# Rescheduling the row-max transpose, its evacuation and the waits around them in the shared attention-output PSUM bank

A Trainium2 kernel in raw Bass, reviewed for correctness before it was run.

## The reference

~~~python
import numpy as np
import jax
import jax.numpy as jnp
def _softmax(x, axis=-1):
    return jax.nn.softmax(x, axis=axis)
def _gelu(x):
    return jax.nn.gelu(x, approximate=True)
def _silu(x):
    return jax.nn.silu(x)
def _sigmoid(x):
    return jax.nn.sigmoid(x)
def _layernorm(x, axis=-1, eps=1e-05):
    m = jnp.mean(x, axis=axis, keepdims=True)
    v = jnp.var(x, axis=axis, keepdims=True)
    return (x - m) / jnp.sqrt(v + eps)
def _scatter_add(tgt, idx, src, axis=0):
    return tgt.at[idx].add(src)
def _segment_sum(src, seg, n):
    return jax.ops.segment_sum(src, seg, n)
kernel_name = 'mk_flamingo_gated_d1_seqx_r4_c88f54'
def setup_inputs(seed: int=0):
    np.random.seed(seed)
    _w = jnp.asarray
    def _rec_inputs():
        import jax
        import jax.numpy as jnp
        _rk = jax.random.key(seed)
        x = -0.0005207 + 1.001 * jax.random.normal(jax.random.fold_in(_rk, 1), (32, 112, 256), jnp.float32)
        _lenS = 112 - jax.random.randint(jax.random.fold_in(_rk, 7), (32,), 0, max(1, 112 // 4) + 1, jnp.int32)
        _lenS2 = 375 - jax.random.randint(jax.random.fold_in(_rk, 8), (32,), 0, max(1, 375 // 4) + 1, jnp.int32)
        _ctx_1024P = jax.random.normal(jax.random.fold_in(_rk, 11), (32, 16, 256), jnp.float32)
        _ctx_1024c = jax.random.dirichlet(jax.random.fold_in(_rk, 511), 0.3 * jnp.ones((16,), jnp.float32), (32, 375))
        _ctx_1024t = jnp.einsum('bsk,bkd->bsd', _ctx_1024c, _ctx_1024P)
        _ctx_1024t = _ctx_1024t * jax.lax.rsqrt(jnp.mean(jnp.square(_ctx_1024t)) + 1e-12) * 0.953939
        ctx_1024 = -0.000514642 + 1.00011 * (_ctx_1024t + 0.3 * jax.random.normal(jax.random.fold_in(_rk, 611), (32, 375, 256), jnp.float32))
        _g = jax.random.normal(jax.random.fold_in(_rk, 9001), (2, 1), jnp.float32)
        _g = jnp.sign(_g) * jnp.maximum(jnp.abs(_g), 1.0) + (_g == 0) * 1.0
        g_xattn = _g[0]
        g_ffn = _g[1]
        return (x, ctx_1024, g_xattn, g_ffn)
    x, ctx_1024, g_xattn, g_ffn = _rec_inputs()
    def _L0_xattn_setup():
        import jax, jax.numpy as jnp
        import numpy as np
        import math
        B, S, D, H = (1, 512, 256, 16)
        DK = D // H
        DH = 64
        LOG_T_MIN = math.log(0.1)
        LOG_T_MAX = math.log(10.0)
        def _linear(x, W, b):
            return x @ W.T + b
        key = jax.random.key(seed)
        ks = jax.random.split(key, 20)
        p = 0.02
        return {'query': jax.random.normal(ks[0], (B, S, D), jnp.float32), 'key': jax.random.normal(ks[1], (B, S, D), jnp.float32), 'value': jax.random.normal(ks[2], (B, S, D), jnp.float32), 'Wq': jax.random.normal(ks[3], (D, D), jnp.float32) * p, 'bq': jax.random.normal(ks[4], (D,), jnp.float32) * p, 'Wk': jax.random.normal(ks[5], (D, D), jnp.float32) * p, 'bk': jax.random.normal(ks[6], (D,), jnp.float32) * p, 'Wv': jax.random.normal(ks[7], (D, D), jnp.float32) * p, 'bv': jax.random.normal(ks[8], (D,), jnp.float32) * p, 'Wo': jax.random.normal(ks[9], (D, D), jnp.float32) * p, 'bo': jax.random.normal(ks[10], (D,), jnp.float32) * p, 'w1': jax.random.normal(ks[11], (DH, 3), jnp.float32) * 0.3, 'b1': jax.random.normal(ks[12], (DH,), jnp.float32) * 0.1, 'w2': jax.random.normal(ks[13], (DH, DH), jnp.float32) * 0.1, 'b2': jax.random.normal(ks[14], (DH,), jnp.float32) * 0.1, 'w3': jax.random.normal(ks[15], (1, DH), jnp.float32) * 0.1, 'b3': jnp.full((1,), (LOG_T_MIN + LOG_T_MAX) / 2, jnp.float32)}
    _L0_xattn_all = _L0_xattn_setup()
    _L0_xattn_in = {k: v for k, v in _L0_xattn_all.items() if k in ('Wq', 'bq', 'Wk', 'bk', 'Wv', 'bv', 'Wo', 'bo', 'w1', 'b1', 'w2', 'b2', 'w3', 'b3')}
    del _L0_xattn_all
    def _L0_ffn_setup():
        import jax, jax.numpy as jnp
        import numpy as np
        HIDDEN = 256
        INNER = 1024
        def _weight_quant(w):
            scale = 1.0 / jnp.clip(jnp.mean(jnp.abs(w)), 1e-05)
            wq = jnp.clip(jnp.round(w * scale), -1.0, 1.0) / scale
            return w + jax.lax.stop_gradient(wq - w)
        def _act_quant(x):
            scale = 127.0 / jnp.clip(jnp.max(jnp.abs(x), axis=-1, keepdims=True), 1e-05)
            xq = jnp.clip(jnp.round(x * scale), -128.0, 127.0) / scale
            return x + jax.lax.stop_gradient(xq - x)
        def _bitlinear(x, w):
            return jnp.einsum('bsi,oi->bso', _act_quant(x), _weight_quant(w))
        key = jax.random.key(seed)
        k0, k1, k2, k3 = jax.random.split(key, 4)
        x = jax.random.normal(k0, (4, 512, HIDDEN), dtype=jnp.float32)
        w_gate = jax.random.normal(k1, (INNER, HIDDEN), dtype=jnp.float32) / np.sqrt(HIDDEN)
        w_up = jax.random.normal(k2, (INNER, HIDDEN), dtype=jnp.float32) / np.sqrt(HIDDEN)
        w_down = jax.random.normal(k3, (HIDDEN, INNER), dtype=jnp.float32) / np.sqrt(INNER)
        return {'x': x, 'w_gate': w_gate, 'w_up': w_up, 'w_down': w_down}
    _L0_ffn_all = _L0_ffn_setup()
    _L0_ffn_in = {k: v for k, v in _L0_ffn_all.items() if k in ('w_gate', 'w_up', 'w_down')}
    del _L0_ffn_all
    return {'x': x, 'ctx_1024': ctx_1024, 'g_xattn': g_xattn, 'g_ffn': g_ffn, 'L0_xattn_Wq': _L0_xattn_in['Wq'], 'L0_xattn_bq': _L0_xattn_in['bq'], 'L0_xattn_Wk': _L0_xattn_in['Wk'], 'L0_xattn_bk': _L0_xattn_in['bk'], 'L0_xattn_Wv': _L0_xattn_in['Wv'], 'L0_xattn_bv': _L0_xattn_in['bv'], 'L0_xattn_Wo': _L0_xattn_in['Wo'], 'L0_xattn_bo': _L0_xattn_in['bo'], 'L0_xattn_w1': _L0_xattn_in['w1'], 'L0_xattn_b1': _L0_xattn_in['b1'], 'L0_xattn_w2': _L0_xattn_in['w2'], 'L0_xattn_b2': _L0_xattn_in['b2'], 'L0_xattn_w3': _L0_xattn_in['w3'], 'L0_xattn_b3': _L0_xattn_in['b3'], 'L0_ffn_w_gate': _L0_ffn_in['w_gate'], 'L0_ffn_w_up': _L0_ffn_in['w_up'], 'L0_ffn_w_down': _L0_ffn_in['w_down']}
def reference(x, ctx_1024, g_xattn, g_ffn, L0_xattn_Wq, L0_xattn_bq, L0_xattn_Wk, L0_xattn_bk, L0_xattn_Wv, L0_xattn_bv, L0_xattn_Wo, L0_xattn_bo, L0_xattn_w1, L0_xattn_b1, L0_xattn_w2, L0_xattn_b2, L0_xattn_w3, L0_xattn_b3, L0_ffn_w_gate, L0_ffn_w_up, L0_ffn_w_down):
    import jax
    import jax.numpy as jnp
    def _L0_xattn_ref(query, key, value, Wq, bq, Wk, bk, Wv, bv, Wo, bo, w1, b1, w2, b2, w3, b3):
        import jax, jax.numpy as jnp
        import numpy as np
        import math
        B, S, D, H = (1, 512, 256, 16)
        DK = D // H
        DH = 64
        LOG_T_MIN = math.log(0.1)
        LOG_T_MAX = math.log(10.0)
        def _linear(x, W, b):
            return x @ W.T + b
        b, sq, d = query.shape
        sk = key.shape[1]
        h, dk = (H, DK)
        Q = _linear(query, Wq, bq).reshape(b, sq, h, dk).transpose(0, 2, 1, 3)
        K = _linear(key, Wk, bk).reshape(b, sk, h, dk).transpose(0, 2, 1, 3)
        V = _linear(value, Wv, bv).reshape(b, sk, h, dk).transpose(0, 2, 1, 3)
        qk = jnp.einsum('bhqd,bhkd->bhqk', Q, K)
        scores = qk / math.sqrt(dk)
        mean_sim = scores.mean(axis=(-2, -1))
        max_sim = scores.max(axis=-1).mean(axis=-1)
        probs = jax.nn.softmax(scores, axis=-1)
        entropy_proxy = jnp.var(probs, axis=-1, ddof=1).mean(axis=-1)
        feats = jnp.stack([mean_sim, max_sim, entropy_proxy], axis=-1)
        hidden = jax.nn.gelu(_linear(feats, w1, b1), approximate=False)
        hidden = jax.nn.gelu(_linear(hidden, w2, b2), approximate=False)
        log_t = jnp.clip(_linear(hidden, w3, b3), LOG_T_MIN, LOG_T_MAX)
        t = jnp.exp(log_t)[..., None]
        attn_scores = qk / (2.0 * t)
        attn = jax.nn.softmax(attn_scores, axis=-1)
        attn = jnp.nan_to_num(attn, nan=0.0)
        out = jnp.einsum('bhqk,bhkd->bhqd', attn, V)
        out = out.transpose(0, 2, 1, 3).reshape(b, sq, d)
        return _linear(out, Wo, bo)
    def _L0_ffn_ref(x, w_gate, w_up, w_down):
        import jax, jax.numpy as jnp
        import numpy as np
        HIDDEN = 256
        INNER = 1024
        def _weight_quant(w):
            scale = 1.0 / jnp.clip(jnp.mean(jnp.abs(w)), 1e-05)
            wq = jnp.clip(jnp.round(w * scale), -1.0, 1.0) / scale
            return w + jax.lax.stop_gradient(wq - w)
        def _act_quant(x):
            scale = 127.0 / jnp.clip(jnp.max(jnp.abs(x), axis=-1, keepdims=True), 1e-05)
            xq = jnp.clip(jnp.round(x * scale), -128.0, 127.0) / scale
            return x + jax.lax.stop_gradient(xq - x)
        def _bitlinear(x, w):
            return jnp.einsum('bsi,oi->bso', _act_quant(x), _weight_quant(w))
        gate = jax.nn.silu(_bitlinear(x, w_gate))
        up = _bitlinear(x, w_up)
        return _bitlinear(gate * up, w_down)
    x = x + jnp.tanh(g_xattn[0]) * _L0_xattn_ref(_layernorm(x, axis=-1), ctx_1024, ctx_1024, L0_xattn_Wq, L0_xattn_bq, L0_xattn_Wk, L0_xattn_bk, L0_xattn_Wv, L0_xattn_bv, L0_xattn_Wo, L0_xattn_bo, L0_xattn_w1, L0_xattn_b1, L0_xattn_w2, L0_xattn_b2, L0_xattn_w3, L0_xattn_b3)
    x = x + jnp.tanh(g_ffn[0]) * _L0_ffn_ref(_layernorm(x, axis=-1), L0_ffn_w_gate, L0_ffn_w_up, L0_ffn_w_down)
    return x
_drawn_inputs = setup_inputs
def setup_inputs(seed=0):
    import zlib
    import numpy as np
    out = dict(_drawn_inputs(seed))
    spreads = {}
    factors = {'L0_xattn_Wq': 8.0,
     'L0_xattn_bq': 8.0,
     'L0_xattn_Wk': 8.0,
     'L0_xattn_bk': 8.0,
     'L0_xattn_bv': 8.0,
     'L0_xattn_bo': 3.462,
     'L0_xattn_w1': 8.0,
     'L0_xattn_b1': 8.0,
     'L0_xattn_w2': 8.0,
     'L0_xattn_b2': 8.0,
     'L0_xattn_w3': 8.0}
    for name, (base, spread) in spreads.items():
        noise = np.random.default_rng([zlib.crc32(name.encode()), seed]).standard_normal(out[name].shape)
        drawn = base * np.exp(spread * noise) if base else spread * noise
        out[name] = jnp.asarray(drawn.astype(out[name].dtype))
    for name, factor in factors.items():
        out[name] = (out[name] * factor).astype(out[name].dtype)
    return out
~~~

## The kernel before

This version failed with a data race:

~~~text
PsumBankConflict: PSUM bank conflict (core 0): PE WRITE(p_o) and the earlier Activation READ(p_o) both use PSUM bank 6, partitions 0-31, and nothing orders them: the earlier instruction is Activation instruction #134 and engine PE is only synchronized with Activation instructions through #129. Two engines may not access one 2048-byte PSUM bank within the same 32-partition quadrant at the same time, reads included and whether or not their bytes overlap (here partitions 0-47 on Activation and 0-31 on PE): the bank is one single-ported RAM per partition and the hardware does not arbitrate. On trn2 the NEFF runs to completion and NRT reports TRAINIUM_NC_ERROR_TYPE_PSUM_COLLISION (NRT_EXEC_COMPLETED_WITH_ERR, code 1004), a colliding read can return corrupted data and a colliding Activation or DVE write is mostly dropped; measured for every pairing of a PE write, an Activation read or write and a DVE read or write in one block, clean across quadrants and across banks. Order the two with a semaphore wait, or put them on different banks. (neuron-cc's scheduler fences such pairs, in a pass concourse does not run; Tile serializes the accesses to each PSUM bank.)
Prior Instruction I-6914 : ACT TensorCopy wait:S[s_m_rows]>=48 out=[dt.bfloat16@nmt_set:[[112, 48], [1, 112]]] in=[dt.bfloat16@p_o_set+896:[[1024, 48], [1, 112]]]  update:S[s_m_copied]++1
[cut]
~~~

Parts that the change does not touch are left out, as marked.

~~~python
import math
from contextlib import ExitStack
import concourse.bass as bass
from concourse import mybir
F32 = mybir.dt.float32
BF16 = mybir.dt.bfloat16
ALU = mybir.AluOpType
ACT = mybir.ActivationFunctionType
AX = mybir.AxisListType
B, SQ, SK, D = 32, 112, 375, 256
H, DK = 16, 16
P = 128
C = D // P
HG = P // DK
KC = 3
KR = P
KEYS = [min(KR, SK - c * KR) for c in range(KC)]
SKP = KC * KR
VW = 32
F = 1024
FC = F // P
DH = 64
LOG_T_MIN, LOG_T_MAX = math.log(0.1), math.log(10.0)
EPS = 1e-5
ROUND = 1.5 * 2.0 ** 23
FLT_MAX = 3.4028234663852886e38
TWO_ONES = 1.0 + 0x3F80 / 2.0 ** 23
PARTS = 3
K_STACK = [0, 1, 2, 0, 1, 0]
STACK = len(K_STACK) * DK
MROW = STACK
SLOTS = 8
RING = 4
KRING = 6
CRING = 6
VRING = 3
SRING = 8
K_AHEAD = 2
Q_AHEAD = 2
V_LAG = 2
BACK = 26
O_LAG = 4
P_LAG = 5
LN_GROUPS = [(0, 1), (1, 4), (4, 10)]
HOMED = 4
LN2 = math.log(2.0)
TILES = B * SQ // P
GROUP = 2
EARLY_TILES = 22
EARLY_GROUPS = EARLY_TILES // GROUP
HRING, XRING, T_LAG, Y_LAG, YRING = 4, 8, 2, 5, 4
ON_DVE = 6
XSC_MIN = 1e-5 * math.sqrt(EPS)
GROUPS = TILES // GROUP
TAIL = SLOTS * B + 2
def gated_block(nc, x_d, ctx_d, cst, out_d):
    qbounce = nc.dram_tensor("qbounce", (KRING, PARTS, DK * H, SQ), BF16).ap()
    x2_d = nc.dram_tensor("x2_dram", (B, SQ, D), F32).ap()
# ... lines 59 to 61 left out
    with es:
        def sb(name, shape, dt=F32):
            return es.enter_context(nc.sbuf_tensor(name, shape, dt))
        def ps(name, shape, dt=F32):
            return es.enter_context(nc.psum_tensor(name, shape, dt))
        def sem(name):
            return es.enter_context(nc.semaphore(name))
# ... lines 69 to 74 left out
        gx, tg, ln2 = sb("gx_sb", [P, 1]), sb("tg_sb", [P, 1]), sb("ln2_sb", [P, 1])
        ident, identb = sb("ident_sb", [P, P]), sb("identb_sb", [P, P], BF16)
        hmask = sb("hmask_sb", [P, HG])
        st1, mv = sb("st1", [SQ, B, 6]), sb("mv", [SQ, B, 2])
# ... lines 79 to 90 left out
        nm = sb("nm", [SQ, RING, H])
        nmp, nmr, nmt = sb("nmp", [SQ, PARTS, H], BF16), sb("nmr", [SQ, H]), sb("nmt", [PARTS * H, SQ], BF16)
        ex = sb("ex", [P, 4, SK])
        stats = sb("stats", [SQ, RING, H, 6])
# ... lines 95 to 105 left out
        LN_REST = LN_GROUPS[-1][1]
        PAIRS = (B - LN_REST) // 2
# ... lines 108 to 111 left out
        FW = D * F // P
# ... lines 113 to 151 left out
        RIDE, RIDE_H, RIDE_G = SK, H // 4 * SQ, H // 4 * SQ + 2 * H
        ride = [p_s[i][:, :, RIDE:RIDE + SQ] for i in range(2)]
        o_acc = p_o[:, 0:H // 4 * SQ].rearrange("p (g q) -> p g q", q=SQ)
        t_m = p_o.ap().bitcast(BF16)[0:PARTS * H, 2 * RIDE_H:2 * RIDE_H + SQ]
        t_h1 = p_o[0:DH, RIDE_H:RIDE_H + 2 * H]
        t_h2 = p_o[0:DH, RIDE_G:RIDE_G + 2 * H]
        t_h3 = p_o[:, RIDE_H:RIDE_H + 2 * H]
        OT_AT, XT_AT = 2, 0
        V_AT = {6: (0, V_LAG), 7: (1, V_LAG), 0: (2, V_LAG + 1)}
        V_COPY_AT = {7: (0, V_LAG), 0: (1, V_LAG + 1), 1: (2, V_LAG + 1)}
# ... lines 162 to 181 left out
        s_ctx = [sem(f"s_ctx{i}") for i in range(CRING)]
        s_pre, s_ln, s_lnq = sem("s_setup_dve"), sem("s_ln_dve"), sem("s_ln_sqrt")
        s_prp, s_pra = sem("s_setup_pool"), sem("s_setup_act")
        s_xn, s_xt, s_xtc = sem("s_xn"), sem("s_xt"), sem("s_xt_copied")
# ... lines 186 to 191 left out
        s_s, s_max, s_e1, s_bn = sem("s_scores"), sem("s_max"), sem("s_exp1"), sem("s_bn")
        s_mp, s_mpx, s_mt, s_mtc, s_mrow = sem("s_m_split"), sem("s_m_chain"), sem("s_m_transposed"), sem("s_m_copied"), sem("s_m_rows")
        s_feat, s_fx, s_fr = sem("s_feats"), sem("s_feat_chain"), sem("s_feat_recip")
        s_h1, s_g1, s_h2, s_g2, s_h3, s_lt, s_ltx, s_c = (sem(f"s_mlp_{i}") for i in ("h1", "g1", "h2", "g2", "h3", "logt", "clip", "c"))
        s_st, s_e2, s_pv, s_oc = sem("s_scores_t"), sem("s_exp2"), sem("s_pv"), sem("s_o_copied")
        s_ob, s_rl, s_on, s_onx, s_ong = (sem(f"s_o_{i}") for i in ("back", "recip", "normed", "guard_chain", "guarded"))
        s_ott, s_otc, s_op, s_xb, s_x2 = sem("s_ot"), sem("s_ot_copied"), sem("s_o_projected"), sem("s_xb"), sem("s_x2")
# ... lines 199 to 212 left out
        WEIGHTS = 11
        PRP_ONES, PRP_ROWS, PRP_LN2, PRP_VA = 1, 3, 4, 4 + VRING
        WQ, IDB, TGBO, W1B = 2, 3, 4, 7
        WRAW_AT, ABS_AT, TOT_AT, VA_AT = (6, 0, 3), (13, 7, 10), 14, 19
        SCALE_AT, LEVELS_AT, SCALED = (18, 15, 16), (21, 16, 18), (3, 1, 2)
        PAIR_AT, PAIR_BN, PAIR_AGGR, ROWS_AT = 2, 8, 9, 9
        TN_TOT, TN_SCALE, TN_TGD = 2, 3, 4
        LN_DONE = 4 * len(LN_GROUPS)
        LN_VPE, LN_ALL = LN_DONE + 1, LN_DONE + 2
        LN_AT, LN_SQRT_AT, LN_RSTD_AT = (None, -16, -6), (None, -13, -4), (None, None, -4)
        FIRST_STACK, X2_AT = -10, -8
        REST_VAR, REST_SQRT, REST_RSTD = PAIR_AT + 3 * PAIRS + 5, PAIR_AT + 3 * PAIRS + 6, PAIR_AT + 3 * PAIRS + 8
# ... lines 225 to 233 left out
        ORDER = ["V2", "Q", "K0", "OP", "K1", "OB", "V0", "V1"]
        OF = {"Q": Q_AHEAD, "V0": -V_LAG, "V1": -V_LAG, "V2": -V_LAG - 1, "OP": -P_LAG, "K0": K_AHEAD, "K1": K_AHEAD, "OB": -O_LAG}
        FIRST, FIRST_KEYS = 2, {-16: (0, 0), -14: (0, 1), -12: (1, 0), -10: (1, 1)}
# ... lines 237 to 248 left out
        def before(piece, n):
# ... lines 250 to 256 left out
            return None
        def pair_of(n):
            return n % 2 == 0 and 2 <= n <= B
        BETWEEN = {SLOTS * (B + 3) + 4: 0, SLOTS * (B + 3) + 6: 1, SLOTS * (B + 3) + 7: 2, SLOTS * (B + 4) + 1: 3, SLOTS * (B + 4) + 3: 4, SLOTS * (B + 4) + 5: 5, SLOTS * (B + 5) + 6: 6}
        X_AT, SQ_AT = TAIL, 7
        VAR_AT, SQRT_AT, RSTD_AT, RSTD_LATE = SLOTS * B + 6, SLOTS * B + 7, SLOTS * (B + 3) + 2, 18
        LATE_AT = {8: EARLY_GROUPS, 11: EARLY_GROUPS + 1, 14: EARLY_GROUPS + 2}
# ... lines 264 to 275 left out
        def _(sp):
# ... lines 277 to 320 left out
            def slot(t):
# ... lines 322 to 327 left out
                if p == 3 and 0 <= n - 1 < B:
                    b = n - 1
                    sp.wait_ge(s_mtc, count(1, b, 1))
                    sp.dma_start(qst[b % KRING][MROW:MROW + PARTS], nmt[:, :]).then_inc(s_mrow, 16)
                if p == 4 and 0 < f < B:
                    bounce_q(f)
# ... lines 334 to 415 left out
        def _(pool):
# ... lines 417 to 454 left out
            def slot(t):
                n, p = divmod(t, SLOTS)
                m, m5 = n - O_LAG, n - P_LAG
                if p == 0 and 0 <= n - 1 < B:
                    b = n - 1
                    src = nm[:, b % RING, :]
                    pool.wait_ge(s_max, count(SLOTS, b, SLOTS))
                    if b > 0:
                        pool.wait_ge(s_mt, count(1, b))
                    nc.gpsimd.tensor_scalar(nmp[:, 0], src, 1.0, 0.0, ALU.mult, ALU.add).then_inc(s_mpx, 1)
                    pool.wait_ge(s_mpx, count(3, b, 1))
                    nc.gpsimd.tensor_tensor(nmr[:, :], src, nmp[:, 0], ALU.subtract).then_inc(s_mpx, 1)
                    pool.wait_ge(s_mpx, count(3, b, 2))
                    nc.gpsimd.tensor_scalar(nmp[:, 1], nmr[:, :], 1.0, 0.0, ALU.mult, ALU.add).then_inc(s_mpx, 1)
                    pool.wait_ge(s_mpx, count(3, b, 3))
                    nc.gpsimd.tensor_tensor(nmp[:, 2], nmr[:, :], nmp[:, 1], ALU.subtract).then_inc(s_mp, 1)
                if p == 1 and pair_of(n - 1):
                    j = (n - 1) // 2
                    pool.wait_ge(s_lt, j)
                    if j > 1:
                        pool.wait_ge(s_c, j - 1)
                    nc.gpsimd.tensor_scalar(ltc[:, :], lt[:, :], LOG_T_MIN, LOG_T_MAX, ALU.max, ALU.min).then_inc(s_ltx, 1)
                if p == 6 and 0 < n + K_AHEAD < B:
                    split_k(n + K_AHEAD, 1)
                if p == 1 and 0 <= m5 < B:
                    if m5 == 0:
                        pool.wait_ge(s_pre, TGBO)
                    else:
                        pool.wait_ge(s_x2, count(1, m5))
                    pool.wait_ge(s_xm[m5 % 2], ring_count(16, m5, 2))
                    nc.gpsimd.tensor_tensor(xm[:, m5 % 2, :], xm[:, m5 % 2, :], bo[0:SQ, :], ALU.add).then_inc(s_xb, 1)
                if p == 3 and 0 < n + Q_AHEAD < B:
                    split_q(n + Q_AHEAD)
                if p == 2 and pair_of(n):
                    j, r0, t0 = n // 2, (n - 2) % RING, (n - 2) % SRING
                    sv = stats[:, r0:r0 + 2].rearrange("q b h s -> q (b h) s")
# ... lines 491 to 512 left out
                    nc.gpsimd.tensor_tensor(fc[:, :], fc[:, :], fe[:, :], ALU.add).then_inc(s_fx, 1)
                if p == 4 and pair_of(n):
                    j = n // 2
                    pool.wait_ge(s_fr, j)
# ... lines 517 to 529 left out
                if p == 7 and 0 <= m < B:
                    pool.wait_ge(s_on, count(1, m, 1))
                    nc.gpsimd.tensor_scalar(onn[:, :], on[:, :], 0.0, -FLT_MAX, ALU.min, ALU.max).then_inc(s_onx, 1)
                    nc.gpsimd.tensor_scalar(on[:, :], on[:, :], FLT_MAX, 0.0, ALU.min, ALU.max).then_inc(s_onx, 1)
                    if m > 0:
                        pool.wait_ge(s_ott, count(1, m))
                    pool.wait_ge(s_onx, count(2, m, 2))
                    nc.gpsimd.tensor_tensor(ong[:, :], onn[:, :], on[:, :], ALU.add).then_inc(s_ong, 1)
                for i in range(3):
                    if t == LEVELS_AT[i]:
                        pool.wait_ge(s_scl, SCALED[i])
                        nc.gpsimd.tensor_scalar(wraw[i], wraw[i], ROUND + 1.0, ROUND - 1.0, ALU.min, ALU.max).then_inc(s_wqx, 1)
                    if t == LEVELS_AT[i] + 1:
                        pool.wait_ge(s_wqx, SCALED[i])
# ... lines 544 to 552 left out
            def quant_group(i):
                pool.wait_ge(s_gr, count(1, i, 1))
                if i == 0:
                    pool.wait_ge(s_qd, 16 * B)
                nc.gpsimd.tensor_scalar(fxn[:, i % 2], fxn[:, i % 2], ROUND + 127.0, ROUND - 128.0, ALU.min, ALU.max).then_inc(s_gk, 1)
                pool.wait_ge(s_gk, count(1, i, 1))
                if i >= 2:
                    pool.wait_ge(s_gt, count(1, i - 2, 1))
                nc.gpsimd.tensor_scalar(fxq[:, i % 2], fxn[:, i % 2], 1.0, -ROUND, ALU.mult, ALU.add).then_inc(s_gq, 1)
            def tile(s):
                n = s - 1
                if 0 <= n < TILES:
# ... lines 565 to 567 left out
                    half = halves(n)[0]
                    nc.gpsimd.tensor_scalar(hr[n % HRING][:, half], hr[n % HRING][:, half], ROUND + 127.0, ROUND - 128.0, ALU.min, ALU.max).then_inc(s_hcl, 1)
                    pool.wait_ge(s_hcl, count(1, n, 1))
                    nc.gpsimd.tensor_scalar(hq[n % HRING][:, half], hr[n % HRING][:, half], 1.0, -ROUND, ALU.mult, ALU.add).then_inc(s_hq, 1)
# ... lines 572 to 582 left out
        def _(dve):
# ... lines 584 to 605 left out
            dve.wait_ge(s_wq, 32)
            chain(nc.vector.tensor_scalar(wq[:, :, :], wq[:, :, :], 0.25, None, ALU.mult), s_pre, 1)
            chain(nc.vector.tensor_scalar(bq[:, :], bq[:, :], 0.25, None, ALU.mult), s_pre, WQ)
            def split_first_q():
                lo, mid, hi = (qp[:, 0, i] for i in range(PARTS))
# ... lines 611 to 623 left out
            def setup(t):
# ... lines 625 to 635 left out
                if t == -6:
                    dve.wait_ge(s_k, 16)
                    chain(nc.vector.tensor_copy(identb[:, :], ident[:, :]), s_pre, IDB)
                if t == 13:
                    dve.wait_ge(s_w, 16 * WEIGHTS)
                    dve.wait_ge(s_pra, 1)
                    chain(nc.vector.tensor_scalar(bo[:, :], bo[:, :], tg[:, 0:1], None, ALU.mult), s_pre, TGBO)
                    for j, s in enumerate((1.0 / (SQ * SK), -1.0 / SQ, 1.0 / (SQ * (SK - 1.0) * (SK // 2) ** 2))):
                        chain(nc.vector.tensor_scalar(w1b[:, j], w1b[:, j], s, None, ALU.mult), s_pre, TGBO + 1 + j)
                j = pair_at(t, PAIR_BN - PAIR_AT)
                if j is not None:
# ... lines 647 to 664 left out
            def slot(t):
                n, p = divmod(t, SLOTS)
                m, m5 = n - O_LAG, n - P_LAG
                def copy_v(b, ch):
                    if ch == 0 and b == 0:
# ... lines 670 to 695 left out
                if p == 6 and 0 <= m < B:
# ... lines 697 to 702 left out
                    nc.vector.tensor_tensor(on[:, :].rearrange("q (h d) -> q h d", d=DK), ob[:, :, 0:DK],
                                            rl[:, :].unsqueeze(2).to_broadcast([SQ, H, DK]), ALU.mult).then_inc(s_on, 1)
                if p == 4 and pair_of(n):
                    j = n // 2
                    dve.wait_ge(s_fx, 9 * (j - 1) + 3)
# ... lines 708 to 803 left out
            def tile(s):
# ... lines 805 to 828 left out
                if n == TILES - 1:
                    half = halves(n)[1]
                    dve.wait_ge(s_hr, count(1, n, 2))
                    nc.vector.tensor_scalar(hr[n % HRING][:, half], hr[n % HRING][:, half], ROUND + 127.0, ROUND - 128.0, ALU.min, ALU.max).then_inc(s_hd, 1)
                    dve.wait_ge(s_hd, 1)
                    dve.wait_ge(s_ht[n % HRING], ring_count(16, n - HRING, HRING))
# ... lines 835 to 847 left out
        def _(act):
# ... lines 849 to 869 left out
            def slot(t):
                n, p = divmod(t, SLOTS)
                m, f = n - O_LAG, n + K_AHEAD
                if t == FIRST_STACK:
                    stack_first()
                if t == 0:
                    act.wait_ge(s_gfl, 32)
                    nc.scalar.activation(tg[:, :], gx[:, :], ACT.Tanh).then_inc(s_pra, 1)
                    nc.scalar.activation(tgf[:, :], gf[:, :], ACT.Tanh).then_inc(s_pra, 1)
                if t == -2:
                    for dst, name in ((w2t, "w2t"), (w3b, "w3b"), (b1, "b1"), (b2, "b2"), (b3, "b3"), (hmask, "hmask")):
                        load(dst, name, s_w)
                if t == 1:
                    load_w(wv, "wvt", s_w)
                if t == 2:
                    load(bv, "bv", s_w)
                if t == 4:
                    act.dma_start(w1b[:, :, :], cst["w1b"]).then_inc(s_w, 16)
                if t == 6:
                    load(bo, "bo", s_w)
                if t == 7:
                    load_w(wo, "wot", s_w)
                def copy_k():
                    c = (p - 3) // 2
                    if f == 0 and c == 0:
                        act.wait_ge(s_bk, 16)
                    act.wait_ge(s_kmm, count(2, f, c + 1))
                    if f > 0:
                        act.wait_ge(s_kp2, count(2, f - 1, c + 1))
                    nc.scalar.activation(kf[:, c], k_home(f, c)[:, 0:SK], ACT.Identity, bias=bk[:, c:c + 1],
                                         accum_out=sumk[:, f % SRING, c:c + 1]).then_inc(s_kc, 1)
                copying = p in (3, 5) and 0 <= f < B
                if copying and not 0 < t < BACK:
                    copy_k()
                for i in range(1, len(LN_GROUPS)):
                    if t == LN_SQRT_AT[i]:
                        act.wait_ge(s_ln, count(4, i, 3))
                        root(*LN_GROUPS[i])
                if p == 7 and pair_of(n):
                    act.wait_ge(s_h2, n // 2)
                    if n > 2:
                        act.wait_ge(s_h3, n // 2 - 1)
                    nc.scalar.activation(hid2[:, :], t_h2, ACT.Gelu, bias=b2[:, 0:1]).then_inc(s_g2, 1)
                if t == REST_SQRT:
                    act.wait_ge(s_ln, LN_VPE)
                    root(LN_REST, B)
                if t == SQRT_AT:
                    act.wait_ge(s_ln2, 1)
                    nc.scalar.activation(sdev2[:, 0:EARLY_TILES], vpe2[:, 0:EARLY_TILES], ACT.Sqrt).then_inc(s_sq2, 1)
                if p == 0 and pair_of(n - 1):
                    act.wait_ge(s_h3, (n - 1) // 2)
                    if n > 3:
                        act.wait_ge(s_ltx, (n - 1) // 2 - 1)
                    nc.scalar.activation(lt[:, :], t_h3, ACT.Identity, bias=b3[:, 0:1]).then_inc(s_lt, 1)
                if p == 2 and pair_of(n - 1):
                    if n == 3:
                        act.wait_ge(s_prp, PRP_LN2)
                    act.wait_ge(s_ltx, (n - 1) // 2)
                    r0 = (n - 3) % RING
                    nc.scalar.activation(ct[:, r0:r0 + 2].rearrange("p b h -> p (b h)"), ltc[:, :], ACT.Exp, scale=-1.0, bias=ln2[:, 0:1]).then_inc(s_c, 1)
                if p == 2 and 0 <= n - 1 < B:
                    b = n - 1
                    act.wait_ge(s_mt, count(1, b, 1))
                    if b > 0:
                        act.wait_ge(s_mrow, count(16, b))
                    nc.scalar.copy(nmt[:, :], t_m).then_inc(s_mtc, 1)
                if p == 4 and 0 <= m < B:
                    act.wait_ge(s_pv, count(4, m, 4))
                    if m > 0:
                        act.wait_ge(s_ob, count(1, m))
                    nc.scalar.copy(oa[:, :, :], o_acc).then_inc(s_oc, 1)
                r = t - BACK - 1
                if 0 <= r < SLOTS * B:
                    nr, pr = divmod(r, SLOTS)
                    if r % 2 == 0 and r >= 4:
                        act.wait_ge(s_pv, count(4, nr, pr // 2 - 1))
                    for i in range(2):
                        h = 2 * pr + i
                        act.wait_ge(s_st, count(2 * SLOTS, nr, h + 1))
                        if h == 0 and nr % 2 == 0:
                            act.wait_ge(s_c, nr // 2 + 1)
                        if r == 0 and i == 0:
                            act.wait_ge(s_fw, 3)
                        nc.scalar.activation(pt[:, (2 * r + i) % 8], st_home(r, i)[:, 0:KC * SQ].rearrange("k (c q) -> k c q", c=KC), ACT.Exp,
                                             scale=ct[:, nr % RING, h:h + 1]).then_inc(s_e2, 1)
                if 0 <= t - 1 < SLOTS * B:
                    ne, pe_ = divmod(t - 1, SLOTS)
                    act.wait_ge(s_max, count(SLOTS, ne, pe_ + 1))
                    if t - 1 >= 2:
                        act.wait_ge(s_bn, count(SLOTS, ne, pe_ - 1))
                    for i in range(2):
                        h = 2 * pe_ + i
                        last = nc.scalar.activation(ex[0:SQ, 2 * ((t - 1) % 2) + i, :], p_s[(t - 1) % 2][0:SQ, i, 0:SK], ACT.Exp,
                                                    bias=nm[:, ne % RING, h:h + 1])
                    last.then_inc(s_e1, 1)
                if copying and 0 < t < BACK:
                    copy_k()
                for i in range(3):
                    if t == ABS_AT[i]:
                        act.wait_ge(s_wl[i], 16)
                        nc.scalar.activation(wq8[i][:, :], wraw[i], ACT.Abs, accum_out=wsum[:, i:i + 1]).then_inc(s_abs, 1)
                    if t == SCALE_AT[i]:
                        act.wait_ge(s_tn, TN_SCALE)
                        nc.scalar.activation(wraw[i], wraw[i], ACT.Copy, scale=wscale[:, i:i + 1], bias=ROUND).then_inc(s_scl, 1)
                if p == 6 and pair_of(n):
                    act.wait_ge(s_h1, n // 2)
                    if n == 2:
                        act.wait_ge(s_w, 16 * WEIGHTS)
                    if n > 2:
                        act.wait_ge(s_h2, n // 2 - 1)
                    nc.scalar.activation(hid1[:, :], t_h1, ACT.Gelu, bias=b1[:, 0:1]).then_inc(s_g1, 1)
                i = group_at(t, 1)
                if i is not None:
                    round_group(i)
            def round_group(i):
                act.wait_ge(s_gx, count(4, i, 4))
                for g in range(GROUP):
                    k = GROUP * i + g
                    last = nc.scalar.activation(fxn[:, i % 2, g], fxn[:, i % 2, g], ACT.Copy, scale=xinv[:, k:k + 1], bias=ROUND)
                last.then_inc(s_gr, 1)
            def tile(s):
                n = s - Y_LAG - 1
                if 0 <= n < TILES - ON_DVE:
                    act.wait_ge(s_y, count(1, n, 1))
                    act.wait_ge(s_ysc, count(1, n, 1))
                    if n >= 2:
                        act.wait_ge(s_yo, count(1, n - 2, 1))
                    nc.scalar.activation(ty[n % 2], p_y[n % 2][:, 0:D], ACT.Copy, scale=ysc[:, n:n + 1]).then_inc(s_yc, 1)
                n = s
                if 0 <= n < TILES:
                    act.wait_ge(s_g, count(1, n, 1))
                    act.wait_ge(s_gs, 4 if n >= EARLY_TILES else 2)
                    if n >= 2:
                        act.wait_ge(s_h, count(1, n - 2, 1))
                    nc.scalar.activation(sg[n % 2].rearrange("p (b k) -> p b k", b=2), p_g[:, :, :], ACT.Silu, scale=gsc[:, n:n + 1]).then_inc(s_sg, 1)
                n = s - 1
                if 0 <= n < TILES:
                    act.wait_ge(s_hinv, count(1, n, 1))
                    if n >= HRING:
# ... lines 1009 to 1019 left out
            timeline(slot, tile)
        @block.tensor
        def _(pe):
            pe.wait_ge(s_prp, PRP_ONES)
            for _ in range(12):
                nc.tensor.matmul(p_t[0][:, 0:P], ones, ones, start=True, stop=True)
            def take(piece, n):
                free = before(piece, n)
                if free is not None:
                    pe.wait_ge(*free)
            def first_key(f, c):
# ... lines 1031 to 1036 left out
                for k in range(C):
                    last = nc.tensor.matmul(p_t[c][:, 0:SK], wk[:, k, c * P:(c + 1) * P], ctxt[:, f, k, :], start=(k == 0), stop=(k == C - 1))
                last.then_inc(s_kmm, 1)
            def slot(t):
                n, p = divmod(t, SLOTS)
                m, m5, f = n - O_LAG, n - P_LAG, n + K_AHEAD
                mm = nc.tensor.matmul
                if t >= 2:
                    pe.wait_ge(s_e1, min(t - 1, SLOTS * B))
                if p == OT_AT and 0 <= m5 < B:
                    pe.wait_ge(s_ong, count(1, m5, 1))
                    if m5 == B - 1:
                        pe.wait_ge(s_e2, 2 * SLOTS * B)
                    for c in range(C):
                        last = nc.tensor.transpose(ride_of(t, m5)[:, c, :], ong[:, c * P:(c + 1) * P], ident[0:SQ, 0:SQ])
                    last.then_inc(s_ott, 1)
                if p == XT_AT and 0 <= n + Q_AHEAD < B:
                    x = n + Q_AHEAD
                    if x == 0:
                        pe.wait_ge(s_k, 16)
                    else:
                        pe.wait_ge(s_xtc, count(1, x))
                    pe.wait_ge(s_xn, count(1, x, 1))
                    for c in range(C):
                        last = nc.tensor.transpose(ride[t % 2][:, c, :], xn[:, c * P:(c + 1) * P], ident[0:SQ, 0:SQ])
                    last.then_inc(s_xt, 1)
                    if t in FIRST_KEYS:
                        first_key(*FIRST_KEYS[t])
                if 0 <= t < SLOTS * B:
                    if p == 0:
                        pe.wait_ge(s_kst[n % KRING], ring_count(192, n, KRING))
                        pe.wait_ge(s_qst[n % KRING], ring_count(48, n, KRING))
                    for i in range(2):
                        h = 2 * p + i
                        last = mm(p_s[t % 2][0:SQ, i, 0:SK], qst[n % KRING][0:STACK, h, :], kst[n % KRING][0:STACK, h, 0:SK], start=True, stop=True)
                    last.then_inc(s_s, 1)
                r = t - BACK
                g = r - 2
                def pv():
                    ng, pg = divmod(g, SLOTS)
                    grp = pg // 2
                    pe.wait_ge(s_e2, count(2 * SLOTS, ng, 4 * grp + 4))
                    if grp == 0:
                        pe.wait_ge(s_vc, count(3, ng, 3))
                        if ng > 0:
                            pe.wait_ge(s_oc, count(1, ng))
                    for c in range(KC):
                        for i in range(4):
                            last = mm(o_acc[VW * i:VW * (i + 1), grp, :], va[ng % VRING][0:KEYS[c], c, 4 * grp + i, :], pt[0:KEYS[c], (2 * (g - 1) + i) % 8, c, :],
                                      start=(c == 0), stop=(c == KC - 1))
                    last.then_inc(s_pv, 1)
                def scores_t():
                    nr, pr = divmod(r, SLOTS)
                    if pr == 0:
                        pe.wait_ge(s_mrow, count(16, nr, 16))
                        if nr == 0:
                            pe.wait_ge(s_prp, PRP_ROWS)
                            pe.wait_ge(s_ones, 16 * (KRING - 1))
                            pe.wait_ge(s_tn, 1)
                    for i in range(2):
                        h = 2 * pr + i
                        same = r - 1 if t <= TAIL else r - 2
                        if t == TAIL + 1:
                            pe.wait_ge(s_e1, SLOTS * B)
                        elif r > 0:
                            pe.wait_ge(s_e2, 2 * same + i + 1)
                        for c in range(KC):
                            last = mm(st_home(r, i)[:, c * SQ:(c + 1) * SQ], kst[nr % KRING][:, h, c * KR:(c + 1) * KR], qst[nr % KRING][:, h, :], start=True, stop=True)
                        last.then_inc(s_st, 1)
                weighted = 0 <= g < SLOTS * B and g % 2 == 1
                if 0 <= r < SLOTS * B and t >= TAIL:
                    scores_t()
                if p == 1 and pair_of(n - 1):
                    pe.wait_ge(s_lt, (n - 1) // 2)
                if p == 3 and 0 <= n - 1 < B:
                    pe.wait_ge(s_mtc, count(1, n - 1, 1))
                if weighted and p in (3, 5):
                    pv()
                if p == 1 and 0 <= n - 1 < B:
                    if n == 1:
                        pe.wait_ge(s_pre, IDB)
                    if 0 <= n - O_LAG - 1:
                        pe.wait_ge(s_oc, min(n - O_LAG, B))
                    pe.wait_ge(s_mp, count(1, n - 1, 1))
                    nc.tensor.transpose(t_m, nmp[:, :, :].rearrange("q r h -> q (r h)"), identb[0:SQ, 0:SQ]).then_inc(s_mt, 1)
                if p == 5 and pair_of(n):
                    j = n // 2
                    if j == 1:
                        pe.wait_ge(s_pre, W1B)
                    if 0 <= m:
                        pe.wait_ge(s_oc, min(count(1, m, 1), B))
                    pe.wait_ge(s_mtc, count(1, n - 1, 1))
                    pe.wait_ge(s_feat, 2 * j)
                    pe.wait_ge(s_fx, 9 * j)
                    r0 = (n - 2) % RING
                    mm(t_h1, w1b[:, 0], prodm[:, :, :, :].rearrange("p b h c -> p (b h c)"), start=True, stop=False)
                    mm(t_h1, w1b[0:SQ, 1], nm[:, r0:r0 + 2].rearrange("q b h -> q (b h)"), start=False, stop=False)
                    mm(t_h1, w1b[0:SQ, 2], fd[:, :], start=False, stop=True).then_inc(s_h1, 1)
                if p == 7 and pair_of(n):
                    pe.wait_ge(s_g1, n // 2)
                    mm(t_h2, w2t[:, :], hid1[:, :], start=True, stop=True).then_inc(s_h2, 1)
                if p == 1 and active("Q", n):
                    take("Q", n)
                    if n + Q_AHEAD == 0:
                        pe.wait_ge(s_pre, WQ)
                    pe.wait_ge(s_xtc, count(1, n + Q_AHEAD, 1))
                    for c in range(C):
                        for k in range(C):
                            last = mm(p_m[:, c * SQ:(c + 1) * SQ], wq[:, k, c * P:(c + 1) * P], xnt[:, k, :], start=(k == 0), stop=(k == C - 1))
                    last.then_inc(s_qmm, 1)
                if weighted and p == 1:
                    pv()
                if p in V_AT and active(f"V{V_AT[p][0]}", n):
                    ch, lag = V_AT[p]
                    v = n - lag
                    take(f"V{ch}", n)
                    if v == 0 and ch == 0:
                        pe.wait_ge(s_w, 16 * WEIGHTS)
                    for k in range(C):
                        last = mm(p_m[0:KEYS[ch], 0:D], ctxt[:, v % CRING, k, ch * KR:ch * KR + KEYS[ch]], wv[:, k, :], start=(k == 0), stop=(k == C - 1))
                    last.then_inc(s_vmm, 1)
                if p == 3 and active("OP", n):
                    take("OP", n)
                    pe.wait_ge(s_otc, count(1, m5, 1))
                    for k in range(C):
                        last = mm(p_m[0:SQ, 0:D], ot[:, k, :], wo[:, k, :], start=(k == 0), stop=(k == C - 1))
                    last.then_inc(s_op, 1)
                if t in FIRST_KEYS and p != XT_AT:
                    first_key(*FIRST_KEYS[t])
                if p in (2, 4) and f >= FIRST and active("K0", n):
                    c = (p - 2) // 2
                    take(f"K{c}", n)
                    if c == 0:
                        pe.wait_ge(s_ctx[f % CRING], ring_count(16, f, CRING))
                    for k in range(C):
                        last = mm(p_m[:, 0:SK], wk[:, k, c * P:(c + 1) * P], ctxt[:, f % CRING, k, :], start=(k == 0), stop=(k == C - 1))
                    last.then_inc(s_kmm, 1)
                if p == 5 and active("OB", n):
                    take("OB", n)
                    pe.wait_ge(s_oc, count(1, m, 1))
                    for g4 in range(H // 4):
                        last = nc.tensor.transpose(p_m[0:SQ, g4 * P:(g4 + 1) * P], oa[:, g4, :], ident[:, :])
                    last.then_inc(s_ob, 1)
                if weighted and p == 7:
                    if pair_of(n):
                        pe.wait_ge(s_g2, n // 2)
                    pv()
                if 0 <= r < SLOTS * B and t < TAIL:
                    scores_t()
                if p == 7 and pair_of(n):
                    pe.wait_ge(s_g2, n // 2)
                    mm(t_h3, w3b[:, :], hid2[:, :], start=True, stop=True).then_inc(s_h3, 1)
                if t == TOT_AT:
                    pe.wait_ge(s_abs, 3)
                    pe.wait_ge(s_prp, PRP_ONES)
                    mm(p_t[0][:, 0:3], ones, wsum[:, :], start=True, stop=True).then_inc(s_tot, 1)
                i = group_at(t, 3)
                if i is not None:
                    if i == 0:
                        pe.wait_ge(s_e1, SLOTS * B)
                    transpose_group(i)
            def transpose_group(i):
                pe.wait_ge(s_gq, count(1, i, 1))
                if i > 0:
                    pe.wait_ge(s_gc, count(1, i))
                for g in range(GROUP):
                    for c in range(C):
                        last = nc.tensor.transpose(p_xq(i)[:, g, c, :], fxq[:, i % 2, g, c * P:(c + 1) * P], identb[:, :])
                last.then_inc(s_gt, 1)
            def product(dst, wm, n):
                for hf in range(2):
                    for k in range(C):
                        last = nc.tensor.matmul(dst[:, hf, :], xqt(n)[:, k, :], wq8[wm][:, k * F + hf * 512:k * F + (hf + 1) * 512],
                                                start=(k == 0), stop=(k == C - 1))
                return last
            def tile(s):
                n = s
                if 0 <= n < TILES:
                    pe.wait_ge(s_gc, count(1, n // GROUP, 1))
                    if n == 0:
                        pe.wait_ge(s_gc, EARLY_GROUPS)
                        pe.wait_ge(s_otc, B - 1)
                        pe.wait_ge(s_fw, 3)
                    else:
                        pe.wait_ge(s_sg, count(1, n))
                    product(p_g, 0, n).then_inc(s_g, 1)
                n = s
                if 0 <= n < TILES:
                    if n == 0:
                        pe.wait_ge(s_e2, 2 * SLOTS * B)
                    else:
                        pe.wait_ge(s_h, count(1, n))
                    product(p_u, 1, n).then_inc(s_u, 1)
                n = s - Y_LAG
                if 0 <= n < TILES:
                    pe.wait_ge(s_ht[n % HRING], ring_count(16, n, HRING))
                    if n == 0:
                        pe.wait_ge(s_oc, B)
                    elif n == 1:
                        pe.wait_ge(s_x2, B)
                    else:
                        pe.wait_ge(s_yo if n - 2 >= TILES - ON_DVE else s_yc, count(1, n - 2, 1))
                    for k in range(FC):
                        last = nc.tensor.matmul(p_y[n % 2][:, 0:D], hqt[n % HRING][:, k * P:(k + 1) * P], wq8[2][:, k * D:(k + 1) * D], start=(k == 0), stop=(k == FC - 1))
                    last.then_inc(s_y, 1)
                if s - 3 in LATE_AT:
# ... lines 1243 to 1246 left out
def kernel(x, ctx_1024, g_xattn, g_ffn, L0_xattn_Wq, L0_xattn_bq, L0_xattn_Wk, L0_xattn_bk, L0_xattn_Wv, L0_xattn_bv,
# ... lines 1248 to 1258 left out
    arrays = {
# ... lines 1260 to 1269 left out
        "ident": np.eye(P, dtype=np.float32), "hmask": np.tile(np.eye(HG, dtype=np.float32), (DK, 1)),
# ... lines 1271 to 1273 left out
    aps = {k[:-5]: nc.dram_tensor(k, a.shape, mybir.dt.from_np(a.dtype), kind="ExternalInput").ap() for k, a in arrays.items()}
    out = nc.dram_tensor("out_dram", (B, SQ, D), F32, kind="ExternalOutput").ap()
# ... lines 1276 to 1278 left out
~~~

## The change

The output accumulator, the transposed negated row maxima and the temperature-MLP results all live in the single PSUM bank of `p_o`, so every tensor-engine write there must follow the last scalar-engine read. The change issues the row-max transpose at the end of slot 0 of each batch instead of in slot 1. The scalar engine copies it out in slot 1, between the second and first exponentials, and the tensor engine waits for that copy just before the slot-1 weighted sum. The MLP's `s_lt` guard moves along with the transpose, and the old slot-3 wait is dropped.

~~~diff
--- before.py
+++ after.py
@@ -926,14 +926,8 @@
                         act.wait_ge(s_prp, PRP_LN2)
                     act.wait_ge(s_ltx, (n - 1) // 2)
                     r0 = (n - 3) % RING
                     nc.scalar.activation(ct[:, r0:r0 + 2].rearrange("p b h -> p (b h)"), ltc[:, :], ACT.Exp, scale=-1.0, bias=ln2[:, 0:1]).then_inc(s_c, 1)
-                if p == 2 and 0 <= n - 1 < B:
-                    b = n - 1
-                    act.wait_ge(s_mt, count(1, b, 1))
-                    if b > 0:
-                        act.wait_ge(s_mrow, count(16, b))
-                    nc.scalar.copy(nmt[:, :], t_m).then_inc(s_mtc, 1)
                 if p == 4 and 0 <= m < B:
                     act.wait_ge(s_pv, count(4, m, 4))
                     if m > 0:
                         act.wait_ge(s_ob, count(1, m))
@@ -951,8 +945,14 @@
                         if r == 0 and i == 0:
                             act.wait_ge(s_fw, 3)
                         nc.scalar.activation(pt[:, (2 * r + i) % 8], st_home(r, i)[:, 0:KC * SQ].rearrange("k (c q) -> k c q", c=KC), ACT.Exp,
                                              scale=ct[:, nr % RING, h:h + 1]).then_inc(s_e2, 1)
+                if p == 1 and 0 <= n - 1 < B:
+                    b = n - 1
+                    act.wait_ge(s_mt, count(1, b, 1))
+                    if b > 0:
+                        act.wait_ge(s_mrow, count(16, b))
+                    nc.scalar.copy(nmt[:, :], t_m).then_inc(s_mtc, 1)
                 if 0 <= t - 1 < SLOTS * B:
                     ne, pe_ = divmod(t - 1, SLOTS)
                     act.wait_ge(s_max, count(SLOTS, ne, pe_ + 1))
                     if t - 1 >= 2:
@@ -1105,21 +1105,10 @@
                         last.then_inc(s_st, 1)
                 weighted = 0 <= g < SLOTS * B and g % 2 == 1
                 if 0 <= r < SLOTS * B and t >= TAIL:
                     scores_t()
-                if p == 1 and pair_of(n - 1):
-                    pe.wait_ge(s_lt, (n - 1) // 2)
-                if p == 3 and 0 <= n - 1 < B:
-                    pe.wait_ge(s_mtc, count(1, n - 1, 1))
                 if weighted and p in (3, 5):
                     pv()
-                if p == 1 and 0 <= n - 1 < B:
-                    if n == 1:
-                        pe.wait_ge(s_pre, IDB)
-                    if 0 <= n - O_LAG - 1:
-                        pe.wait_ge(s_oc, min(n - O_LAG, B))
-                    pe.wait_ge(s_mp, count(1, n - 1, 1))
-                    nc.tensor.transpose(t_m, nmp[:, :, :].rearrange("q r h -> q (r h)"), identb[0:SQ, 0:SQ]).then_inc(s_mt, 1)
                 if p == 5 and pair_of(n):
                     j = n // 2
                     if j == 1:
                         pe.wait_ge(s_pre, W1B)
@@ -1143,8 +1132,10 @@
                     for c in range(C):
                         for k in range(C):
                             last = mm(p_m[:, c * SQ:(c + 1) * SQ], wq[:, k, c * P:(c + 1) * P], xnt[:, k, :], start=(k == 0), stop=(k == C - 1))
                     last.then_inc(s_qmm, 1)
+                if p == 1 and 0 <= n - 1 < B:
+                    pe.wait_ge(s_mtc, count(1, n - 1, 1))
                 if weighted and p == 1:
                     pv()
                 if p in V_AT and active(f"V{V_AT[p][0]}", n):
                     ch, lag = V_AT[p]
@@ -1185,8 +1176,17 @@
                     scores_t()
                 if p == 7 and pair_of(n):
                     pe.wait_ge(s_g2, n // 2)
                     mm(t_h3, w3b[:, :], hid2[:, :], start=True, stop=True).then_inc(s_h3, 1)
+                if p == 0 and 0 <= n - 1 < B:
+                    if n == 1:
+                        pe.wait_ge(s_pre, IDB)
+                    if 0 <= n - O_LAG - 1:
+                        pe.wait_ge(s_oc, min(n - O_LAG, B))
+                    if pair_of(n - 1):
+                        pe.wait_ge(s_lt, (n - 1) // 2)
+                    pe.wait_ge(s_mp, count(1, n - 1, 1))
+                    nc.tensor.transpose(t_m, nmp[:, :, :].rearrange("q r h -> q (r h)"), identb[0:SQ, 0:SQ]).then_inc(s_mt, 1)
                 if t == TOT_AT:
                     pe.wait_ge(s_abs, 3)
                     pe.wait_ge(s_prp, PRP_ONES)
                     mm(p_t[0][:, 0:3], ones, wsum[:, :], start=True, stop=True).then_inc(s_tot, 1)
~~~

## The check

The check is the build for the chip, then a run in the instruction-level simulator with its race detector on. The run must end, and the outputs must be finite and agree with the reference within bounds. The ways it can end:

A. it passes
B. a data race: two accesses to the same memory (SBUF, PSUM or DRAM) that nothing orders, a PSUM bank conflict among them
C. a semaphore race: a wait that different increments can meet, or an increment or clear that is not ordered with a wait and can change what the wait sees
D. deadlock or hang: instructions wait on each other for ever, whether the build finds the cycle, the simulator stops, or the run times out
E. NaN or inf turns up in an output or on the way
F. wrong values: finite, but they differ from the reference by more than the check allows
G. a read of memory that was never written or still holds another tile's data, or an access out of bounds
H. the build refuses the kernel: no space, an operand or instruction that the hardware rules do not allow, or a check of the builder such as low-precision accumulation
I. the chip stops the program with an error

## The review, before the run

**Bank `p_o` (least trust).** It holds `o_acc` (fp32 columns 0–447), `t_m` (448–503), `t_h1`/`t_h3` (448–479) and `t_h2` (480–511). As the Trainium skill's PSUM page states, two engines on one bank and quadrant must be ordered even when their bytes differ. So every PE write has to be ordered against every ACT read.

For batch step n the accesses run as follows.
- ACT reads: `lt` at 8n, `nmt` at 8n+1, `oa` at 8n+4, `hid1` at 8n+6, `hid2` at 8n+7.
- PE writes: `t_m` at the end of 8n, `pv` at 8n+1, 8n+3, 8n+5 and 8n+7, `t_h1` at 8n+5, `t_h2` and `t_h3` at 8n+7.

Each PE write is ordered as follows.
- `t_m` waits for `s_lt` when `pair_of(n - 1)`. It also waits for `s_oc` ≥ n−4, which is the copy at 8(n−1)+4.
- `pv` at 8n+1 now follows `pe.wait_ge(s_mtc, count(1, n - 1, 1))`. No `p_o` write lies between the transpose and that wait, so the reported pair (b = 3, slot 33) is closed.
- `pv` at 8n+3 needs nothing more, because ACT reads nothing new from the bank before 8n+4.
- `pv` at 8n+5 belongs to ng = n−3 and waits for `s_oc` ≥ n−3, the copy at 8n+4. For ng = 0 there was no copy. `t_h1` waits for `s_oc` and `s_mtc`.
- `t_h2` waits for `s_g1`. `pv` at 8n+7 and `t_h3` wait for `s_g2` on pair steps.

**Lost guard at the end.** The old `s_lt` wait also ran for n = 33, and the new one sits inside `0 <= n-1 < B`. ACT reads the last `t_h3` at slot 264, and the next PE write is `pv` at slot 265. There g = 237, ng = 29, grp = 2, so `pv` waits for `s_e2` ≥ 16·29+12 = 476. That is r = 237, which ACT issues in slot 264 after the `lt` read. ACT is in order, so this is still ordered.

**Other dropped order.** The slot-3 `s_mtc` wait is dominated by the `s_mtc` wait in slot 1. In slots 8n+1 with n ≤ 32, `s_e1` ≥ 8n already covers the `lt` read.

**Deadlock.**
- The transpose in PE slot 8n needs `s_mp` = n, hence Pool's chain and `s_max` = 8n. That is the maximum of slot 8n−1, whose scores PE issued one slot earlier.
- It also needs `s_lt` from ACT slot 8n, before that slot's exponentials, and an `s_oc` several slots old.
- ACT slot 8n+1 first runs exp2 for r = 8n−26. That needs `scores_t` from PE slot 8n and `s_pv` = 4(n−4)+2 from PE slot 8n−1. Only then does it wait for `s_mt`.
- The exponential for scores 8n follows the copy, and PE slot 8n+1 only needs `s_e1` ≥ 8n from ACT slot 8n.
- The DVE V copy that Q waits for stands behind the statistics of slot 8n, which need only `s_e1` ≥ 8n−1 from ACT slot 8n−1, so it closes no cycle.
- At n = 32 the slots are 256 and 257, before `TAIL` = 258, so `scores_t` still runs in its early-slot order.

**Counts.** `s_mt` and `s_mtc` each rise once for n = 1..32, as before, and SP, Pool and PE wait for at most 32. Each has one incrementing engine.

**Buffers.**
- `nmt`: ACT waits for `s_mrow` ≥ 16b. That DMA was issued at SP slot 8(n−1)+3.
- `nmp`: Pool waits for `s_mt` ≥ b before rewriting it. PE reads it after `s_mp`.
- `qst` rows from `MROW`: the last reader of the ring slot is `scores_t` of batch b−6, at PE slot 8b−15. That is before the transpose that releases the DMA.
- `identb`: the `s_pre, IDB` wait moved along with the n = 1 transpose.

**Written bits and bytes.** The bf16 transpose clears bits for the bank in its quadrants. Each `pv()` call finishes its three-chunk groups, and the `t_h1` group is three consecutive matmuls, so no accumulation is open. The bytes `t_m` shares with `t_h3` are free after `s_lt`.

**Shapes and numerics.** Operands, dtypes and arithmetic are unchanged. The output starts at byte 1792 with an even count of 112.

Residual doubt: the earlier run stopped near slot 33, so apart from what the change drops or moves there, the tail and the FFN phase rest on code this change does not touch and that is partly cut.

Chances: A 0.81, B 0.08, C 0.01, D 0.05, E 0.01, F 0.02, G 0.01, H 0.005, I 0.005.

Forecast: A

## The result

The version passed the check. It also gave the right result on a Trainium2 chip.

## Why

**The earlier conflict fixes the place to watch.** The tool names a copy from `p_o` into `nmt` that waits for `S[s_m_rows]>=48`. With `act.wait_ge(s_mrow, count(16, b))` that gives b = 3 and n = 4, so the old copy stood in ACT slot 34. The old PE stream issued that transpose in slot 33 and then, in the same slot, the `weighted and p == 1` call of `pv()`. Its wait is `s_e2` ≥ 12, which is r = 5 in ACT slot 32, well before the copy. The old `s_mtc` wait came only in slot 35, so nothing ordered the copy and this `pv()`.

**The new order closes it.** The transpose now ends PE slot 8n. `pe.wait_ge(s_mtc, count(1, n - 1, 1))` stands in slot 8n+1, directly before that slot's `pv()`. The printed lines between the two write no part of `p_o`. The wait is outside `if weighted and p == 1:`, so it also holds for n = 1 to 3, when no `pv()` runs in slot 8n+1.

**Before the transpose.** It must follow the reads of `o_acc`, `t_h1`, `t_h2` and `t_h3`.
- The `oa` copy in slot 8(n−1)+4 raises `s_oc` to n−4, the value in `pe.wait_ge(s_oc, min(n - O_LAG, B))`.
- The `hid1` read is ordered by `s_g1`, which PE waits for before `t_h2`, and the `hid2` read by `s_g2`, which PE waits for before `t_h3`.
- The `lt` read is ordered by `pe.wait_ge(s_lt, (n - 1) // 2)`.

This last wait carries the most at n = 3. There r = 24 − 26 = −2, so slot 24 has no `scores_t()`, and the latest ACT point that the printed PE waits show is `s_e1` ≥ 23, from ACT slot 23, while `lt` is read in ACT slot 24. From n = 5 on, `scores_t()` in slot 8n waits for `s_e2` ≥ 2r, met in ACT slot 8n after the `lt` read. A version that left the `s_lt` wait behind in slot 8n+1 would, by the printed waits, leave the n = 3 transpose unordered with that read (not run; the wait in `take("V2", n)` depends on lines left out).

**The lost `s_lt` wait at n = 33.** The next `p_o` write is `pv()` in slot 265. It needs `s_e2` ≥ 476, met by r = 237 in ACT slot 264, after the last `lt` read there.

**No cycle.** In PE order, slot 8n runs `scores_t()` for r = 8n−26, then the transpose, and slot 8n+1 waits for the copy. In ACT order, slot 8n+1 runs the exponentials of that same r, then the copy. ACT therefore first needs PE work that already lies before PE's wait. Had the transpose and the `s_mtc` wait both stood before `scores_t()` in slot 8n, PE would hold back the scores that ACT needs before it reaches the copy. From n = 4 on that is a deadlock (not run).

**Numbers.** No operand, shape or dtype changed. The transpose may clear the bank's written-bits, but each `pv()` call completes its three-chunk groups and the `t_h1` matmuls are consecutive, so no accumulation is open when it runs.

**Not settled.** Only the old order and this order were run, and no single wait was taken out. Much of DVE's part, `count` and `st_home` are left out, so the freedom from cycles through DVE rests on the passing run as much as on reading. Nothing shown tells whether the new order is faster or slower.

## On a chip

A simulator pass does not by itself show that a bank collision cannot occur on silicon: the Trainium skill's page "PSUM — Partial Sum Buffer" says the hardware does not arbitrate and that colliding reads mostly return wrong data. Here the chip run also gave the right result, which supports the ordering without proving it for every timing.

## The review in hindsight

The forecast was right. The deciding step was the list of the ACT reads and PE writes of `p_o` by slot in a batch step, followed by "No `p_o` write lies between the transpose and that wait, so the reported pair (b = 3, slot 33) is closed." It placed the reported pair at b = 3 and slot 33, and named the `pv()` in slot 8n+1 that the old waits missed.

The check of the lost guard at n = 33 was also needed, because the edit put the `s_lt` wait under a narrower condition; the count of 476 against ACT slot 264 closed it.

One point stayed unsaid: the `s_lt` wait is the only printed guard of the transpose against the `lt` read at n = 3, while from n = 5 on `scores_t()` covers that read as well. This does not weaken the verdict. The statement about DVE's V copy leans on lines that are partly left out.

## What to carry to other kernels

When several results share one PSUM bank, list every read and write of the bank by slot and engine, and find for each access what orders it after the earlier accesses by other engines to the same 32-partition quadrants, reads against reads included, whether or not the bytes overlap. When a producer moves to another slot, move the waits that guard it, and check the first trips, where other waits do not yet run, and the last, where a narrower condition drops one. Then set both engines' streams in code order and see that whatever the consumer needs first lies before the producer's wait.
